# A change to a kernel

A Trainium2 kernel in raw Bass. Each change is traced through the code before it is run; then its result is given, and at the end why.

## The inputs

From the reference program:

~~~python
kernel_name = 'mk_gnn_preln_d4_gnn_r64_a3c9f1'
~~~

The reference program's inputs, by name, type and shape:

~~~text
x: float32 [100000, 16]
src: int32 [50000]
dst: int32 [50000]
edge_attr_2: float32 [50000, 2]
edge_type_8: int32 [50000]
edge_weight: float32 [50000]
L0_gnn_weight: float32 [4, 4, 16, 16]
L1_gnn_pre_w1: float32 [16, 256]
L1_gnn_pre_b1: float32 [256]
L1_gnn_pre_w2: float32 [256, 256]
L1_gnn_pre_b2: float32 [256]
L1_gnn_conv_w: float32 [256, 256]
L1_gnn_conv_b: float32 [256]
L1_gnn_post_w1: float32 [512, 256]
L1_gnn_post_b1: float32 [256]
L1_gnn_post_w2: float32 [256, 16]
L1_gnn_post_b2: float32 [16]
L2_gnn_W1: float32 [8, 16, 32]
L2_gnn_root1: float32 [16, 32]
L2_gnn_b1: float32 [32]
L2_gnn_W2: float32 [8, 32, 16]
L2_gnn_root2: float32 [32, 16]
L2_gnn_b2: float32 [16]
~~~

## The kernel

This version passes the check below. Parts that the changes do not touch are left out, as marked.

~~~python
from contextlib import ExitStack
import concourse.bass as bass
from concourse import mybir
P = 128
NODES, EDGES, F, F2, HID, RELS, BASIS, STEPS = 100000, 50000, 16, 32, 256, 8, 4, 4
NODE_PARTS = 125
NODE_COLS = NODES // NODE_PARTS
COLS = 392
SLOTS = COLS * P
GROUP, RING = 8, 7
BODY = GROUP * RING
TURNS = COLS // BODY
FULL_PARTS = EDGES // COLS
REST = EDGES - FULL_PARTS * COLS
REC = 8
# ... lines 16 to 22 stand in the diff
NG, NS = 4, 8
QUAD, MIDS = 4, 5
AHEAD = 6
KINDS = {"m": 0, "z": 1}
EPS = 1e-5
fp32, fp16, bf16, i32 = mybir.dt.float32, mybir.dt.float16, mybir.dt.bfloat16, mybir.dt.int32
ALU = mybir.AluOpType
ACT = mybir.ActivationFunctionType
AX = mybir.AxisListType.X
class Chain:
    def __init__(self, eng, sem, turn=None, per_turn=0, before=0):
        self.eng, self.sem, self.n = eng, sem, before
        self.turn, self.per_turn = turn, per_turn
    def do(self, ins):
        ins.then_inc(self.sem, 1)
        self.n += 1
        return self
    def sync(self):
        base = 0 if self.turn is None else self.turn * self.per_turn
        self.eng.wait_ge(self.sem, base + self.n)
class Phase:
# ... lines 44 to 46 left out
        self.nc, self.name, self.ctx, self.own = nc, name, ExitStack(), []
# ... lines 48 to 54 left out
    def sb(self, name, shape, dt=fp32):
        return self.ctx.enter_context(self.nc.sbuf_tensor(f"{self.name}_{name}", shape, dt))
    def ps(self, name, shape, dt=fp32):
        return self.ctx.enter_context(self.nc.psum_tensor(f"{self.name}_{name}", shape, dt))
    def sem(self, name):
        sem = self.ctx.enter_context(self.nc.semaphore(f"{self.name}_{name}"))
        self.own.append(sem.num)
        return sem
# ... lines 63 to 69 left out
        def _(sp):
            first = 0
            for n in range(1, len(nums) + 1):
                if n == len(nums) or nums[n] != nums[n - 1] + 1:
                    sp.sem_clear(range(nums[first], nums[n - 1] + 1))
                    first = n
class PoolRing:
    def __init__(self, ctx, nc, name="all"):
        self.sems = [ctx.enter_context(nc.semaphore(f"pool_dma_{name}{g}")) for g in range(2 * AHEAD + 4)]
        self.before = [0] * len(self.sems)
    def done(self, eng, slot, count):
        eng.wait_ge(self.sems[slot], self.before[slot] + count)
    def end_phase(self, slots, count):
# ... lines 83 to 89 stand in the diff
def turns(eng, body, count=TURNS):
    body(0, True)
    with eng.Fori(1, count) as t:
        body(t, False)
class NormSteps:
    def __init__(self, ph, nc, s, piece, add_table, out_table):
        N = NODE_PARTS
# ... lines 97 to 105 left out
        self.landed, self.used, self.own, self.centred, self.squared, self.varied, self.rooted, self.done, self.stored, self.tick = (
            ph.sem("norm_" + n) for n in ("landed", "used", "own", "centred", "squared", "varied", "rooted", "done", "stored", "tick"))
# ... lines 108 to 115 left out
    def dve(self, dve, i):
        nc, piece, OWN = self.nc, self.piece, 7
        x = self.s["x"][0:NODE_PARTS, bass.ds(i * (piece * F), piece * F)]
        by_node = lambda ap: ap.rearrange("p (n f) -> p n f", f=F)
        spread = lambda ap: ap.unsqueeze(2).to_broadcast([NODE_PARTS, piece, F])
# ... lines 121 to 123 left out
        def add():
            if self.src is not None:
                dve.wait_ge(self.landed, 32 * (i + 1))
                more = self.more[:].rearrange("p (n f) -> p n f", f=self.wide)
                if self.wide > F:
                    nc.vector.tensor_copy(self.s["place"][0:NODE_PARTS, bass.ds(i * piece, piece)], more[:, :, F])
# ... lines 130 to 136 left out
        def centre():
            dve.wait_ge(self.own, OWN * i + 2)
            wait(dve, self.done, i)
            nc.vector.tensor_tensor(by_node(self.cent[:]), by_node(x), spread(self.mean[:]), ALU.subtract).then_inc(self.centred, 1)
# ... lines 141 to 180 left out
def setup_phase(nc, d, s):
    with Phase(nc, "su") as ph:
# ... lines 183 to 189 left out
        loaded = {n: ph.sem("loaded_" + n) for n in ("src", "dst", "typ", "wts", "attr")}
        ring = s["ring"]
        rest = {n: g for g, n in enumerate(("after", "src", "dst", "typ", "wts", "attr"))}
        own, vown, tick = ph.sem("own"), ph.sem("vown"), ph.sem("tick")
        block = ph.block()
# ... lines 195 to 198 left out
        def whole(eng, n):
            tile, dram = flat[n]
            by_part(eng, tile[0:FULL_PARTS, :], dram[0:full].rearrange("(p j) -> p j", j=COLS), loaded[n])
        @block.gpsimd
        def _(pool):
            nc.gpsimd.memset(s["ident"][:], 0.0).then_inc(own, 1)
            nc.gpsimd.memset(tri[:], 1.0).then_inc(own, 1)
            nc.gpsimd.iota(iota_i[:], pattern=[[1, LO]], base=0, channel_multiplier=0).then_inc(masked, 1)
            nc.gpsimd.iota(row_i[:], pattern=[[0, 1]], base=0, channel_multiplier=1).then_inc(masked, 1)
            for m, n in enumerate(("dst", "src", "typ", "wts")):
                tile, dram = flat[n]
                pool.wait_ge(filled, m + 2)
                pool.sem_inc(tick, 1)
                if m == 0:
                    pool.dma_start(s["after"][FULL_PARTS - 1:FULL_PARTS, :],
                                   d["dst"][full:full + 2].rearrange("(p j) -> p j", p=1)).then_inc(ring.sems[rest["after"]], 16)
                pool.dma_start(tile[FULL_PARTS:FULL_PARTS + 1, 0:REST],
                               dram[full:EDGES].rearrange("(p j) -> p j", p=1)).then_inc(ring.sems[rest[n]], 16)
            pool.wait_ge(filled, 6)
            pool.sem_inc(tick, 1)
            pool.dma_start(attr[FULL_PARTS:FULL_PARTS + 1, 0:REST, :],
                           ea[full:EDGES, :].rearrange("(p j) w -> p j w", p=1)).then_inc(ring.sems[rest["attr"]], 16)
            pool.wait_ge(own, 2)
            nc.gpsimd.affine_select(out=s["ident"][:], in_=s["ident"][:], compare_op=ALU.not_equal, fill=1.0,
                                    base=0, pattern=[[-1, P]], channel_multiplier=1).then_inc(masked, 1)
            nc.gpsimd.affine_select(out=tri[:], in_=tri[:], compare_op=ALU.is_gt, fill=0.0,
                                    base=0, pattern=[[1, P]], channel_multiplier=-1).then_inc(masked, 1)
        @block.vector
        def _(dve):
# ... lines 228 to 239 left out
            dve.wait_ge(loaded["dst"], 32)
# ... lines 241 to 243 left out
            dve.wait_ge(loaded["src"], 32)
# ... lines 245 to 247 left out
            dve.wait_ge(loaded["typ"], 32)
            ring.done(dve, rest["typ"], 16)
            nc.vector.tensor_copy(s["rec_b"][:, :, 2], keys["typ"][:])
            dve.wait_ge(loaded["wts"], 32)
            ring.done(dve, rest["wts"], 16)
            nc.vector.tensor_copy(s["rec_a"][:, :, 2], wts[:])
            dve.wait_ge(loaded["attr"], 32)
# ... lines 255 to 259 left out
            nc.vector.tensor_copy(s["iota"][:], iota_i[:, 0:32])
# ... lines 261 to 265 left out
        def _(act):
            act.wait_ge(filled, 6)
            whole(act, "wts")
            by_part(act, attr[0:FULL_PARTS, :, :], ea[0:full, :].rearrange("(p j) w -> p j w", j=COLS), loaded["attr"])
        @block.sync
        def _(sp):
            sp.wait_ge(filled, 1)
            by_part(sp, s["after"][0:FULL_PARTS - 1, :], d["dst"][COLS:full].rearrange("(p j) -> p j", j=COLS)[:, 0:2], s["after_in"])
            for m, n in enumerate(("dst", "src", "typ")):
                sp.wait_ge(filled, m + 2)
                whole(sp, n)
            sp.wait_ge(loaded["attr"], 32)
            node_dma(sp, s["x"][0:NODE_PARTS, :], node_rows(d["x"]), s["x_in"])
    s["ring"].end_phase(range(6), 16)
def descent_phase(nc, s, flag, sorted_dst):
    with Phase(nc, "desc") as ph:
# ... lines 282 to 284 left out
        after = ph.sb("after", [P, 1])
        total_ps = ph.ps("total_ps", [P, 8])
        own, found, counted = (ph.sem(n) for n in ("own", "found", "counted"))
        block = ph.block()
        key = s["rec_b"][:, :, 0]
        @block.sync
        def _(sp):
            sp.dma_start(sorted_dst.rearrange("(p j) w -> p j w", j=COLS), s["rec_b"][:]).then_inc(s["dst_out"], 16)
# ... lines 293 to 296 left out
            c.do(nc.vector.tensor_copy(after[:], s["after"][:, 0:1]))
# ... lines 298 to 308 left out
        def _(pe):
            pe.wait_ge(found, 1)
            nc.tensor.matmul(total_ps[:, 0:1], s["ones16"][:], any16[:], start=True, stop=True).then_inc(counted, 1)
def histogram_phase(nc, s, name, rec, scratch):
    with Phase(nc, name) as ph:
# ... lines 314 to 316 left out
        width = {"lo_a": 16, "lo_b": 32, "hi_a": 16, "hi_b": 16}
# ... lines 318 to 327 left out
        own, taken, peown = ph.sem("own"), ph.sem("taken"), ph.sem("peown")
        split = {"lo": 32, "hi": 16}
        block = ph.block()
# ... lines 331 to 391 left out
        def _(sp):
            sp.wait_ge(taken, 2)
            sp.dma_start(scratch["lo"].rearrange("(a b) -> a b", a=16), count["lo"][:]).then_inc(peown, 16)
            sp.dma_start(scratch["hi"].rearrange("(a b) -> a b", a=16), count["hi"][:]).then_inc(peown, 16)
            sp.wait_ge(peown, 32)
            sp.dma_start(flat["lo"][:], scratch["lo"].partition_broadcast(P)).then_inc(flattened, 16)
            sp.dma_start(flat["hi"][:], scratch["hi"].partition_broadcast(P)).then_inc(flattened, 16)
            sp.wait_ge(flattened, 32)
# ... lines 400 to 413 left out
def sort_pass(nc, s, name, rec, minus_digit, base, buckets, out, first, aside=None, normed=None):
    NO, SHARE, NJ = 8, 4, 4
    with Phase(nc, name) as ph:
# ... lines 417 to 426 left out
        data = ph.sb("data", [P, RING, GROUP * REC])
# ... lines 428 to 431 left out
        placed, staged, turn_sem, own = ph.sem("placed"), ph.sem("staged"), ph.sem("turn"), ph.sem("own")
        ring = s["ring"]
# ... lines 434 to 438 left out
        block = ph.block()
# ... lines 440 to 445 left out
        def _(dve):
            nc.vector.tensor_scalar(digit[:], minus_digit[:].rearrange("p (n f) -> p n f", f=SHARE)[:, :, SHARE - 1], -1.0, None,
                                    ALU.mult).then_inc(made, 1)
            nc.vector.tensor_copy(seen[:, 0, :], base[:]).then_inc(seen_added, 1)
# ... lines 450 to 506 left out
        def _(pe):
            def sum_columns(t, first_turn):
                for k in range(BODY):
                    b = k % NO
                    if k >= NO or not first_turn:
                        pe.wait_ge(rank_read, t * BODY + k - NO + 1)
                    pe.wait_ge(seen_added, t * BODY + k + 1)
                    wait_hot(pe, t, k)
                    dst = sums[:, b, 0:buckets]
                    nc.tensor.matmul(dst, s["ones16"][:], seen[:, b, :], start=True, stop=False)
                    nc.tensor.matmul(dst, s["earlier16"][:], hot[:, b, :], start=False, stop=True).then_inc(summed, 1)
            turns(pe, sum_columns)
# ... lines 519 to 553 left out
            def _(sp):
                aside(sp)
        if norm:
            @block.sync
            def _(sp):
                norm.store(sp, 0)
                turns(sp, lambda t, first: norm.store(sp, t + 1))
                sp.wait_ge(norm.stored, 32 * (TURNS + 1))
        @block.gpsimd
        def _(pool):
            def move(t, first_turn):
                for g in range(RING):
# ... lines 566 to 569 left out
                    for k in range(GROUP):
                        pool.indirect_dma_start(
                            out=out, out_offset=bass.IndirectOffsetOnAxis(ap=place[:, g, k:k + 1], axis=0),
                            in_=data[:, g, k * REC:(k + 1) * REC], in_offset=None).then_inc(ring.sems[g], 16)
# ... lines 574 to 577 left out
def reload_phase(nc, s, name, rec, table):
    with Phase(nc, name) as ph:
        loaded, own = ph.sem("loaded"), ph.sem("own")
        ki = ph.sb("ki", [P, COLS], i32)
        block = ph.block()
        @block.sync
        def _(sp):
            sp.dma_start(rec[:], table.rearrange("(p j) w -> p j w", j=COLS)).then_inc(loaded, 16)
        @block.vector
        def _(dve):
            dve.wait_ge(loaded, 16)
            c = Chain(dve, own)
            c.do(nc.vector.tensor_copy(ki[:], rec[:, :, 0]))
            c.sync()
            c.do(nc.vector.tensor_scalar(ki[:], ki[:], LO_BITS, None, ALU.logical_shift_right))
            c.sync()
            c.do(nc.vector.tensor_scalar(s["minus_hi"][:], ki[:], -1.0, None, ALU.mult))
            c.sync()
# ... lines 596 to 598 left out
        block = ph.block()
        @block.sync
        def _(sp):
            sp.sem_inc(entered, 1)
        @block.gpsimd
        def _(pool):
            pool.wait_ge(entered, 1)
        @block.scalar
        def _(act):
            act.wait_ge(entered, 1)
        @block.vector
        def _(dve):
            dve.wait_ge(entered, 1)
        @block.tensor
        def _(pe):
            pe.wait_ge(entered, 1)
def sort_records(nc, s, n, rec, scratch, halfway, out, aside=None, normed=None):
    histogram_phase(nc, s, "hist_" + n, rec, scratch)
    sort_pass(nc, s, "low_" + n, rec, s["minus_lo"], s["base_lo"], LO, halfway, True, aside)
    reload_phase(nc, s, "reload_" + n, rec, halfway)
    sort_pass(nc, s, "high_" + n, rec, s["minus_hi"], s["base_hi"], HI, out, False, normed=normed)
def order_phase(nc, s, name, table, o, payload):
    with Phase(nc, name) as ph:
        rec = ph.sb("rec", [P, COLS, REC])
# ... lines 623 to 633 stand in the diff
            sp.wait_ge(cleared, 2)
            by_part(sp, before[1:P, :], rows[0:P - 1, COLS - 1, :], loaded)
            by_part(sp, after[0:P - 1, :], rows[1:P, 0, :], loaded)
        @block.vector
# ... lines 638 to 645 stand in the diff
            c.do(nc.vector.tensor_copy(o["other"][:], rec[:, :, 1]))
            for dst, field in payload:
                c.do(nc.vector.tensor_copy(dst, rec[:, :, field] if isinstance(field, int) else rec[:, :, field[0]:field[1]]))
            c.sync()
            c.do(nc.vector.tensor_copy(o["gather"][:, 0:COLS], o["other"][:]))
            c.do(nc.vector.tensor_tensor(o["same"][:, 1:COLS], key[:, 1:COLS], key[:, 0:COLS - 1], ALU.is_equal))
            c.do(nc.vector.tensor_tensor(open_[:, 0:COLS - 1], key[:, 0:COLS - 1], key[:, 1:COLS], ALU.is_equal))
            c.do(nc.vector.tensor_tensor(open_[:, COLS - 1:COLS], key[:, COLS - 1:COLS], after[:, 0:1], ALU.is_equal))
# ... lines 654 to 661 stand in the diff
            dve.sem_inc(flags, 1)
            dve.wait_ge(turned, 1)
            c.do(nc.vector.tensor_copy(o["cross"][:], flag_ps[:, 0, :]))
            c.do(nc.vector.tensor_copy(o["span"][:], flag_ps[:, 1, :]))
            c.sync()
        @block.tensor
        def _(pe):
            pe.wait_ge(flags, 1)
            nc.tensor.transpose(flag_ps[:, 0, :], flag[:, 0, :], s["ident"][:])
            nc.tensor.transpose(flag_ps[:, 1, :], flag[:, 1, :], s["ident"][:]).then_inc(turned, 1)
def scan_turn(nc, dve, own, o, msgs, width, t, first):
# ... lines 673 to 675 left out
    for f in range(width):
        before = 0.0 if first else msgs[:, bass.ds(t * BODY - 1, 1), f]
# ... lines 678 to 680 left out
def relation_weights(nc, dve, sem, s, kind, inverse, hot, weights, t):
    cols = bass.ds(t * BODY, BODY)
    wait(dve, sem, 2 * t)
    nc.vector.tensor_tensor(hot[:], s["iota"][:, 0:RELS].unsqueeze(1).to_broadcast([P, BODY, RELS]),
# ... lines 685 to 689 left out
def message_phase(nc, s, name, table, fin, o, wpad, weights, terms, fout, msgs, relation=None, keep=None, next_gather=None):
    per = P // fin
# ... lines 692 to 695 left out
    width = table.shape[1]
    with Phase(nc, name) as ph:
        idx = ph.sb("idx", [P, RING, GROUP], i32)
        rows = ph.sb("rows", [P, RING, GROUP * width])
# ... lines 700 to 706 left out
        staged, turned, copied = ph.sem("staged"), ph.sem("turned"), ph.sem("copied")
# ... lines 708 to 710 left out
        ring = s["ring"]
        block = ph.block()
        by_edge = lambda g: rows[:, g, :].rearrange("p (k f) -> p k f", f=width)
        @block.gpsimd
        def _(pool):
            def fetch(t, first):
                for g in range(RING):
                    pool.wait_ge(staged, RING * t + g + 1)
                    pool.sem_inc(tick, 1)
                    if not first:
                        if next_gather is None:
                            pool.wait_ge(turned, RING * (t - 1) + g + 1)
# ... lines 723 to 725 left out
                    for k in range(GROUP):
                        pool.indirect_dma_start(
                            out=rows[:, g, k * width:(k + 1) * width], out_offset=None, in_=table,
                            in_offset=bass.IndirectOffsetOnAxis(ap=idx[:, g, k:k + 1], axis=0)).then_inc(ring.sems[g], 16)
            turns(pool, fetch)
        @block.scalar
        def _(act):
            for g in range(RING):
                nc.scalar.copy(idx[:, g, :], gather[:, g * GROUP:(g + 1) * GROUP]).then_inc(staged, 1)
            def stage(t, first):
                for g in range(RING):
                    ring.done(act, g, 16 * GROUP * (t + 1))
                    nc.scalar.copy(idx[:, g, :], gather[:, bass.ds((t + 1) * BODY + g * GROUP, GROUP)]).then_inc(staged, 1)
                    if next_gather is not None:
                        if not first:
                            act.wait_ge(turned, RING * (t - 1) + g + 1)
                        nc.scalar.copy(packed[:, g, :].rearrange("p (k f) -> p k f", f=fin), by_edge(g)[:, :, 0:fin]).then_inc(placed, 1)
                        nc.scalar.copy(next_gather[:, bass.ds(t * BODY + g * GROUP, GROUP)], by_edge(g)[:, :, fin]).then_inc(placed, 1)
                    act.wait_ge(turned, RING * t + g + 1)
# ... lines 745 to 751 left out
        def _(pe):
            def multiply(t, first):
                for g in range(RING):
# ... lines 755 to 764 left out
                    last.then_inc(turned, 1)
# ... lines 766 to 803 left out
def second_relation_phase(nc, s, name, table, places, o, w, kept_rows, relation, msgs):
    terms, fin, fout = RELS, F2, F
    per, nt, nw, cpb = 4, 2, RELS * F, 4
    nb = GROUP // cpb
    with Phase(nc, name) as ph:
# ... lines 809 to 818 left out
        ring = s["ring"]
        block = ph.block()
        @block.gpsimd
        def _(pool):
            def fetch(t, first):
                for g in range(RING):
# ... lines 825 to 829 left out
                    for k in range(GROUP):
                        pool.indirect_dma_start(
                            out=sums[:, g, k * fin:(k + 1) * fin], out_offset=None, in_=table,
                            in_offset=bass.IndirectOffsetOnAxis(ap=idx[:, g, k:k + 1], axis=0)).then_inc(ring.sems[g], 16)
            turns(pool, fetch)
        @block.scalar
        def _(act):
            for g in range(RING):
                nc.scalar.copy(idx[:, g, :], places[:, g * GROUP:(g + 1) * GROUP]).then_inc(staged, 1)
            def stage(t, first):
                for g in range(RING):
                    ring.done(act, g, 16 * GROUP * (t + 1))
                    nc.scalar.copy(idx[:, g, :], places[:, bass.ds((t + 1) * BODY + g * GROUP, GROUP)]).then_inc(staged, 1)
                    act.wait_ge(mid_made, RING * t + g + 1)
                    if g > 0 or not first:
                        act.wait_ge(bank_full, nb * (RING * t + g))
                    nc.scalar.activation(mid_t[:], mid_ps[:, 0:nt * P], ACT.Relu, bias=w["bias1"][:, 0:1]).then_inc(mid_ok, 1)
            turns(act, stage)
# ... lines 848 to 893 left out
def carry_phase(nc, s, name, o, msgs, width):
    with Phase(nc, name) as ph:
        into = ph.sb("into", [F2, P])
        mult = ph.sb("mult", [F2, P])
# ... lines 898 to 900 left out
        own, scanned, turned, chained, back = (ph.sem(n) for n in ("own", "scanned", "turned", "chained", "back"))
        block = ph.block()
        w = width
        @block.vector
        def _(dve):
            c = Chain(dve, own)
# ... lines 907 to 911 left out
            dve.wait_ge(turned, 1)
# ... lines 913 to 925 left out
        def _(pe):
            pe.wait_ge(scanned, 1)
            nc.tensor.transpose(last_ps[0:w, 0:P], msgs[:, COLS - 1, 0:w], s["ident"][:]).then_inc(turned, 1)
            pe.wait_ge(chained, 1)
            nc.tensor.transpose(carry_ps[:, 0:w], carry_t[0:w, :], s["ident"][0:w, 0:w]).then_inc(back, 1)
def write_phase(nc, s, name, o, parts, width, table, beside=None):
    with Phase(nc, name) as ph:
        idx = ph.sb("idx", [P, RING, GROUP], i32)
        data = ph.sb("data", [P, RING, GROUP * width])
        staged, tick = ph.sem("staged"), ph.sem("tick")
        ring = s["ring"]
        block = ph.block()
# ... lines 938 to 940 left out
        def _(act):
            def stage(t, first):
                for g in range(RING):
                    if not first:
                        ring.done(act, g, 16 * GROUP * t)
                    col = bass.ds(t * BODY + g * GROUP, GROUP)
                    nc.scalar.copy(idx[:, g, :], o["write"][:, col]).then_inc(staged, 1)
                    for msgs, at, wide in parts:
                        nc.scalar.copy(data[:, g, :].rearrange("p (k w) -> p k w", w=width)[:, :, at:at + wide],
                                       msgs[:, col, :]).then_inc(staged, 1)
            turns(act, stage)
        @block.gpsimd
        def _(pool):
            def put(t, first):
                for g in range(RING):
                    pool.wait_ge(staged, (1 + len(parts)) * (RING * t + g + 1))
                    pool.sem_inc(tick, 1)
# ... lines 958 to 965 stand in the diff
    s["ring"].end_phase(range(RING), 16 * GROUP * TURNS)
def norm_phase(nc, s, name, add_table, out_table, place):
    PIECE = 100
    W = PIECE * F
    NP = NODE_COLS // PIECE
    N = NODE_PARTS
    with Phase(nc, name) as ph:
        wa, wh = (F if t is None else t.shape[1] for t in (add_table, out_table))
        add = ph.sb("add", [N, 2, PIECE * wa])
# ... lines 975 to 978 left out
        own, centred, squared, varied, rooted, done = (ph.sem(n) for n in ("own", "centred", "squared", "varied", "rooted", "done"))
# ... lines 980 to 982 left out
        block = ph.block()
# ... lines 984 to 988 left out
        def _(sp):
            for i in range(NP):
                if src is not None:
                    if i >= 2:
                        sp.wait_ge(used, i - 1)
                    node_dma(sp, add[:, i % 2, :], src[:, i * PIECE * wa:(i + 1) * PIECE * wa], landed[i % 2])
        @block.vector
        def _(dve):
            c = Chain(dve, own)
            def centre(i):
# ... lines 999 to 1010 left out
                nc.vector.tensor_tensor(by_node(cent[:, i % 2, :]), by_node(x), spread(mean[:]),
                                        ALU.subtract).then_inc(centred, 1)
# ... lines 1013 to 1056 left out
def basis_phase(nc, s, attr, basis, place):
    B = BASIS
    with Phase(nc, "hat") as ph:
# ... lines 1060 to 1063 left out
        numbered = ph.sem("numbered")
        own, set_, far, near = ph.sem("own"), ph.sem("set"), ph.sem("far"), ph.sem("near")
        block = ph.block()
        @block.vector
        def _(dve):
            dve.wait_ge(numbered, 1)
            nc.vector.tensor_copy(place, place_i[:])
            for u in range(B):
                nc.vector.memset(shift[:, u:u + 1], 1.0 - u * 2.0 / (B - 1)).then_inc(set_, 1)
            dve.wait_ge(near, 1)
            nc.vector.tensor_tensor(basis[:].rearrange("p e (u v) -> p e u v", v=B),
                                    hat[:, 0, :, :].unsqueeze(3).to_broadcast([P, COLS, B, B]),
                                    hat[:, 1, :, :].unsqueeze(2).to_broadcast([P, COLS, B, B]), ALU.mult).then_inc(own, 1)
            dve.wait_ge(own, 1)
        @block.gpsimd
        def _(pool):
            nc.gpsimd.iota(place_i[:], pattern=[[1, COLS]], base=1, channel_multiplier=COLS).then_inc(numbered, 1)
        @block.scalar
        def _(act):
            act.wait_ge(set_, B)
            for a in range(2):
                for u in range(B):
                    nc.scalar.activation(away[:, a, :, u], attr[:, :, a], ACT.Abs, bias=shift[:, u:u + 1]).then_inc(far, 1)
            act.wait_ge(far, 2 * B)
            nc.scalar.activation(hat[:], away[:], ACT.Relu, bias=s["ones"][:, 0:1], scale=-(B - 1) / 2.0).then_inc(near, 1)
def pad_phase(nc, name, tiles, places):
    with Phase(nc, name) as ph:
        zeroed, loaded = ph.sem("zeroed"), ph.sem("loaded")
        block = ph.block()
        @block.vector
        def _(dve):
            for tile in tiles:
                nc.vector.memset(tile, 0.0).then_inc(zeroed, 1)
        @block.sync
        def _(sp):
            sp.wait_ge(zeroed, len(tiles))
            for place, source in places:
                sp.dma_start(place, source).then_inc(loaded, 16)
            if places:
                sp.wait_ge(loaded, 16 * len(places))
# ... lines 1104 to 1113 left out
        self.eng, self.own, self.done = eng, own, done
# ... lines 1115 to 1125 left out
def split_phase(nc, name, rows, width, loads, out, copies, ones=None):
    with Phase(nc, name) as ph:
        full = ph.sb("full", [rows, width])
        parts = ph.sb("parts", [rows, 3, width], bf16)
        loaded, own, split, laid = (ph.sem(n) for n in ("loaded", "own", "split", "laid"))
        block = ph.block()
        @block.sync
        def _(sp):
            for columns, source in loads:
                sp.dma_start(full[:, columns], source).then_inc(loaded, 16)
            sp.wait_ge(split, 1)
            for n in range(copies):
                sp.dma_start(out[rows * n:rows * (n + 1), :], parts[:, n % 3, :]).then_inc(laid, 16)
            sp.wait_ge(laid, 16 * copies)
        @block.vector
        def _(dve):
            if ones is not None:
                nc.vector.memset(ones, 1.0)
            dve.wait_ge(loaded, 16 * len(loads))
            c = Chain(dve, own)
            for n in range(3):
                c.do(nc.vector.tensor_copy(parts[:, n, :], full[:]))
                c.sync()
                if n < 2:
                    c.do(nc.vector.tensor_tensor(full[:], full[:], parts[:, n, :], ALU.subtract))
                    c.sync()
            dve.sem_inc(split, 1)
def fold_phase(nc, s, d, w):
    H2 = HID // P
    with Phase(nc, "fold") as ph:
# ... lines 1156 to 1163 left out
        loaded, turned, copied, made, own = (ph.sem(n) for n in ("loaded", "turned", "copied", "made", "own"))
        block = ph.block()
# ... lines 1166 to 1170 left out
        def _(sp):
            for tile, m in mats:
                sp.dma_start(tile, m.rearrange("(h p) o -> p h o", p=P)).then_inc(loaded, 16)
            for tile, v in vecs:
                for h in range(H2):
                    sp.dma_start(tile[:, h:h + 1], v[h * P:(h + 1) * P].rearrange("(p a) -> p a", a=1)).then_inc(loaded, 16)
            sp.wait_ge(loaded, 16 * (4 + 4 * H2))
        @block.tensor
        def _(pe):
            pe.wait_ge(loaded, 16 * (4 + 4 * H2))
# ... lines 1181 to 1183 left out
            last.then_inc(turned, 1)
# ... lines 1185 to 1198 left out
        def _(dve):
            dve.wait_ge(turned, 1)
            nc.vector.tensor_copy(pre_t[:], turn_ps[:]).then_inc(copied, 1)
            dve.wait_ge(made, 1)
            for m, n in enumerate(("msg", "self")):
                nc.vector.tensor_copy(w[n][:], prod_ps[n][:])
                nc.vector.tensor_tensor(w[n + "_b"][:], bias_ps[:, m * H2:(m + 1) * H2], bias[n][:], ALU.add)
def slot(q):
    return 2 * (q % QUAD) + q // QUAD
def fetch_rows(pool, ring, table, rows, numbers, kind, c):
    b, e = c % AHEAD, KINDS[kind]
    for k in range(CHUNK):
        pool.indirect_dma_start(
            out=rows[:, b, e, k * F:(k + 1) * F], out_offset=None, in_=table,
            in_offset=bass.IndirectOffsetOnAxis(ap=numbers[:, c * CHUNK + k:c * CHUNK + k + 1], axis=0)).then_inc(ring.sems[2 * b + e], 16)
def node_mlp_phase(nc, s, w, add_table, table, out, tiles, edge_rows):
    N, W, WO = NODE_PARTS, NCHUNK * F, NCHUNK * (F + 1)
# ... lines 1216 to 1220 left out
    PUT = 2 * AHEAD + 2
    with Phase(nc, "nmlp") as ph:
# ... lines 1223 to 1229 left out
        res_rows = ph.sb("res_rows", [N, 2, WO])
        rows_ps, hid_ps, mid_ps = ph.ps("rows_ps", [P, 2, 1024], bf16), ph.ps("hid_ps", [P, 2, 512]), ph.ps("mid_ps", [P, 2, 512])
        res_ps, back_ps = ph.ps("res_ps", [P, 512]), ph.ps("back_ps", [P, 512])
        turned, rows_ok, hid_made, hid_ok = ph.sem("turned"), ph.sem("rows_ok"), ph.sem("hid_made"), ph.sem("hid_ok")
        mid_made, mid_ok, added, res_ok = ph.sem("mid_made"), ph.sem("mid_ok"), ph.sem("added"), ph.sem("res_ok")
        back, back_ok, tick = ph.sem("back"), ph.sem("back_ok"), ph.sem("tick")
        split, own, cleared = ph.sem("split"), ph.sem("own"), ph.sem("cleared")
        landed = [ph.sem(f"landed{b}") for b in range(2)]
        ring = s["ring"]
        block = ph.block()
# ... lines 1240 to 1258 left out
        def _(pe):
            def transpose(u):
# ... lines 1261 to 1267 left out
                last.then_inc(turned, 1)
# ... lines 1269 to 1316 left out
        def _(act):
            def copy(u):
                act.wait_ge(turned, u + 1)
# ... lines 1320 to 1352 left out
        def _(dve):
            splits = Split(dve, own, split)
            def start_split(c):
                dve.wait_ge(landed[c % 2], 32 * (c // 2 + 1))
                wait(dve, turned, NS * (c - 1))
# ... lines 1358 to 1364 left out
            nc.vector.memset(res_rows[:], 0.0).then_inc(cleared, 1)
# ... lines 1366 to 1369 left out
            dve.wait_ge(cleared, 1)
# ... lines 1371 to 1392 left out
        def _(pool):
            ahead = [(kind, c) for c in range(AHEAD) for kind in "mz"]
            first = PACE * PIECES // NS - 1
            for c in range(CHUNKS):
                pool.wait_ge(back_ok, c + 1)
                pool.sem_inc(tick, 1)
                pool.dma_start(dst[:, c * WO:(c + 1) * WO], res_rows[:, c % 2, :]).then_inc(ring.sems[PUT + c % 2], 16)
# ... lines 1400 to 1408 left out
def tile_order_phase(nc, s, name, o, flats, same_flat, tiles, first_numbers):
    Q, B = 98, COLS // 98
    with Phase(nc, name) as ph:
# ... lines 1412 to 1415 left out
        made, out, landed, turned, own, numbered = (ph.sem(n) for n in ("made", "out", "landed", "turned", "own", "numbered"))
        number = ph.sb("number", [P, CHUNK], i32)
        block = ph.block()
        @block.gpsimd
        def _(pool):
            nc.gpsimd.iota(number[:], pattern=[[P, CHUNK]], base=1, channel_multiplier=1).then_inc(numbered, 1)
        @block.vector
        def _(dve):
            c = Chain(dve, own)
            c.do(nc.vector.tensor_scalar(clamped[:], o["key"][:], float(NODES - 1), None, ALU.min))
            c.do(nc.vector.tensor_copy(same16[:, 1:COLS], o["same"][:, 1:COLS]))
            c.do(nc.vector.tensor_copy(same16[:, 0:1], o["goes_on"][:]))
            c.sync()
            dve.sem_inc(made, 1)
            dve.wait_ge(turned, 1)
            for a in range(3):
                nc.vector.tensor_copy(tiles[a][:], turned_ps[:, a, 0:COLS])
            dve.wait_ge(numbered, 1)
            nc.vector.tensor_copy(first_numbers[:], number[:])
        @block.sync
        def _(sp):
            sp.wait_ge(made, 1)
            for a, src in enumerate((o["other"], clamped, o["write"])):
                sp.dma_start(flats[a].rearrange("(p j) -> p j", j=COLS), src[:]).then_inc(out, 16)
            sp.dma_start(same_flat.rearrange("(p j) -> p j", j=COLS), same16[:]).then_inc(out, 16)
            sp.wait_ge(out, 64)
            for a in range(3):
                sp.dma_start(back[:, a, :, :], flats[a].rearrange("(b q p) -> q b p", q=Q, p=P)).then_inc(landed, 16)
            sp.wait_ge(landed, 48)
        @block.tensor
        def _(pe):
            pe.wait_ge(landed, 48)
            for a in range(3):
                for b in range(B):
                    last = nc.tensor.transpose(turned_ps[:, a, b * Q:(b + 1) * Q], back[:, a, b, :], s["ident"][0:Q, 0:Q])
            last.then_inc(turned, 1)
def edge_mlp_phase(nc, s, w, table, tiles, same_flat, out, rows):
# ... lines 1453 to 1455 left out
    PUT = 2 * AHEAD
    units = [(kind, c, q) for c in range(NC) for kind in "mz" for q in range(Q)]
    order = {unit: u for u, unit in enumerate(units)}
    with Phase(nc, "emlp") as ph:
# ... lines 1460 to 1466 left out
        res_rows = ph.sb("res_rows", [P, 2, CHUNK * (F + 1)])
        rows_ps, hid_ps, mid_ps = ph.ps("rows_ps", [P, 2, 1024], bf16), ph.ps("hid_ps", [P, 2, 512]), ph.ps("mid_ps", [P, 2, 512])
        res_ps, back_ps = ph.ps("res_ps", [P, 512]), ph.ps("back_ps", [P, 512])
        tick, turned, rows_ok = ph.sem("tick"), ph.sem("turned"), ph.sem("rows_ok")
# ... lines 1471 to 1473 left out
        own = {n: ph.sem("own_" + n) for n in KINDS}
        same_in = ph.sem("same_in")
        ring = s["ring"]
        block = ph.block()
# ... lines 1478 to 1480 left out
        def _(sp):
            for c in range(NC):
                wait(sp, scanned, Q * c)
                sp.dma_start(same[:], same_flat[c * E:(c + 1) * E].partition_broadcast(P)).then_inc(same_in, 16)
        @block.gpsimd
        def _(pool):
            def put(c):
                b = c % 2
                pool.wait_ge(back_ok, c + 1)
                pool.sem_inc(tick, 1)
# ... lines 1491 to 1498 stand in the diff
                fetch_rows(pool, ring, table, rows, tiles[KINDS[kind]], kind, c)
            fetch("m", AHEAD)
            for c in range(NC):
                if c + AHEAD < NC:
                    fetch("z", c + AHEAD)
                if c >= 1:
                    put(c - 1)
# ... lines 1506 to 1508 left out
            for b in range(2):
                ring.done(pool, PUT + b, ROUND * (NC // 2))
        @block.tensor
        def _(pe):
            def transpose(kind, c, q):
# ... lines 1514 to 1520 left out
                last.then_inc(turned, 1)
# ... lines 1522 to 1579 left out
        def _(act):
            def copy(u):
                act.wait_ge(turned, u + 1)
# ... lines 1583 to 1606 left out
        def _(dve):
            splits = {n: Split(dve, own[n], split[n]) for n in KINDS}
            def start_split(kind, c):
                b, e = c % AHEAD, KINDS[kind]
                ring.done(dve, 2 * b + e, ROUND * (c // AHEAD + 1))
                if c > 0:
                    dve.wait_ge(turned, order[kind, c - 1, Q - 1] + 1)
# ... lines 1614 to 1669 left out
def count_beside(nc, s, o, kind, inverse, ph, block):
    R = RELS
    hot = ph.sb("hot", [P, COLS, R])
    seen = ph.sb("seen", [P, COLS, R])
    after = ph.sb("after", [P, COLS])
    in_last = ph.sb("in_last", [P, COLS])
    own_count = ph.sb("own_count", [P, COLS])
    into, mult, carry_t = ph.sb("into", [R, P]), ph.sb("mult", [R, P]), ph.sb("carry_t", [R, P])
    carry = ph.sb("carry", [P, R])
    edge_ps, carry_ps = ph.ps("edge_ps", [R, 512]), ph.ps("carry_ps", [P, 512])
    own, ready, turned, chained, back = (ph.sem("count_" + n) for n in ("own", "ready", "turned", "chained", "back"))
    @block.vector
    def _(dve):
        c = Chain(dve, own)
        c.do(nc.vector.tensor_tensor(hot[:], s["iota"][:, 0:R].unsqueeze(1).to_broadcast([P, COLS, R]),
                                     kind[:].unsqueeze(2).to_broadcast([P, COLS, R]), ALU.is_equal))
        c.do(nc.vector.tensor_copy(after[:, 0:COLS - 1], o["same"][:, 1:COLS]))
        c.do(nc.vector.memset(after[:, COLS - 1:COLS], 0.0))
        c.do(nc.vector.tensor_scalar(in_last[:], o["key"][:], o["key"][:, COLS - 1:COLS], None, ALU.is_equal))
# ... lines 1689 to 1696 left out
        dve.wait_ge(turned, 1)
# ... lines 1698 to 1716 left out
        dve.wait_ge(turned, 2)
# ... lines 1718 to 1736 left out
    def _(pe):
        for n in range(2):
            pe.wait_ge(ready, n + 1)
            col = COLS - 1 if n == 0 else 0
            nc.tensor.transpose(edge_ps[:, 0:P], seen[:, col, :], s["ident"][:]).then_inc(turned, 1)
            pe.wait_ge(chained, n + 1)
            nc.tensor.transpose(carry_ps[:, 0:R], carry_t[:], s["ident"][0:R, 0:R]).then_inc(back, 1)
def relation_node_phase(nc, s, w, table, sums_table, out_table):
# ... lines 1745 to 1748 left out
    with Phase(nc, "nrel") as ph:
# ... lines 1750 to 1761 left out
        turned, rows_ok, sums_turned, mid_made = (ph.sem(n) for n in ("turned", "rows_ok", "sums_turned", "mid_made"))
        mid_out, mid_sum, mid_ok = (ph.sem(n) for n in ("mid_out", "mid_sum", "mid_ok"))
        out_made, out_ok, back = (ph.sem(n) for n in ("out_made", "out_ok", "back"))
        x_own, x_done, own, centred, squared = (ph.sem(n) for n in ("x_own", "x_done", "own", "centred", "squared"))
# ... lines 1766 to 1769 left out
        block = ph.block()
# ... lines 1771 to 1809 left out
        def _(pool):
            def pack(t, first):
                for k in range(R5):
                    pool.wait_ge(landed[k], 64 * (t + 1))
                    if not first:
                        pool.wait_ge(sums_turned, R5 * (t - 1) + k + 1)
                    pool.sem_inc(pool_tick, 1)
                    nc.gpsimd.tensor_copy(by_node(packed_rows[:, k, :]), rows_by_node(k)[:, :, 0:F])
                    nc.gpsimd.tensor_copy(packed_sums[:, k, :].rearrange("p (n f) -> p n f", f=F2),
                                          sums_by_node(k)[:, :, 0:F2]).then_inc(packed, 1)
            turns(pool, pack, NT)
        @block.tensor
        def _(pe):
            def turn_rows(t, k):
# ... lines 1824 to 1829 left out
                last.then_inc(turned, 1)
# ... lines 1831 to 1877 left out
        def _(act):
            def copy_rows(t, k):
                c = R5 * t + k
                act.wait_ge(turned, c + 1)
# ... lines 1882 to 1923 left out
        def _(dve):
# ... lines 1925 to 1929 left out
            def centre(t, k):
# ... lines 1931 to 1943 left out
                nc.vector.tensor_tensor(by_node(cent[:, k, :]), by_node(x), spread(mean[:]), ALU.subtract).then_inc(centred, 1)
# ... lines 1945 to 1981 left out
def propagate_phase(nc, s, name, table, gather, weight, o, msgs, next_gather=None):
    width = F if next_gather is None else F + 1
    with Phase(nc, name) as ph:
# ... lines 1985 to 1987 left out
        ring = s["ring"]
        block = ph.block()
        @block.gpsimd
        def _(pool):
            def fetch(t, first):
                for g in range(RING):
# ... lines 1994 to 1998 left out
                    for k in range(GROUP):
                        pool.indirect_dma_start(
                            out=rows[:, g, k * width:(k + 1) * width], out_offset=None, in_=table,
                            in_offset=bass.IndirectOffsetOnAxis(ap=idx[:, g, k:k + 1], axis=0)).then_inc(ring.sems[g], 16)
            turns(pool, fetch)
        @block.scalar
        def _(act):
            for g in range(RING):
                nc.scalar.copy(idx[:, g, :], gather[:, g * GROUP:(g + 1) * GROUP]).then_inc(staged, 1)
            def stage(t, first):
                for g in range(RING):
                    ring.done(act, g, 16 * GROUP * (t + 1))
                    nc.scalar.copy(idx[:, g, :], gather[:, bass.ds((t + 1) * BODY + g * GROUP, GROUP)]).then_inc(staged, 1)
            turns(act, stage)
        @block.vector
        def _(dve):
            def scale(t, first):
                for g in range(RING):
                    ring.done(dve, g, 16 * GROUP * (t + 1))
                    col = bass.ds(t * BODY + g * GROUP, GROUP)
                    row = rows[:, g, :].rearrange("p (k f) -> p k f", f=width)
# ... lines 2020 to 2027 left out
def keep_phase(nc, name, msgs, table):
    with Phase(nc, name) as ph:
        stored = ph.sem("stored")
        block = ph.block()
        @block.sync
        def _(sp):
            sp.dma_start(table[1:1 + SLOTS, :].rearrange("(p j) f -> p j f", j=COLS), msgs).then_inc(stored, 16)
            sp.wait_ge(stored, 16)
def finish_phase(nc, s, table, out):
    PARTS, N = 5, NODE_PARTS
    W = NODE_COLS * F // PARTS
    with Phase(nc, "fin") as ph:
        add = ph.sb("add", [N, PARTS, W])
        summed, stored = ph.sem("summed"), ph.sem("stored")
        landed = [ph.sem(f"landed{i}") for i in range(PARTS)]
        block = ph.block()
        src, dst = node_rows(table), node_rows(out)
        @block.sync
        def _(sp):
            for i in range(PARTS):
                node_dma(sp, add[:, i, :], src[:, i * W:(i + 1) * W], landed[i])
            for i in range(PARTS):
                sp.wait_ge(summed, i + 1)
                node_dma(sp, dst[:, i * W:(i + 1) * W], add[:, i, :], stored)
            sp.wait_ge(stored, 32 * PARTS)
        @block.vector
        def _(dve):
            for i in range(PARTS):
                dve.wait_ge(landed[i], 32)
                nc.vector.tensor_tensor(add[:, i, :], s["x"][0:N, i * W:(i + 1) * W], add[:, i, :], ALU.add).then_inc(summed, 1)
# ... lines 2058 to 2064 stand in the diff
    sums2 = internal("sums2", (SLOTS + 1, F2))
    scratch = {"lo": internal("count_lo", (LO,)), "hi": internal("count_hi", (HI,))}
    sorted_once, sorted_src, sorted_dst = (internal(n, (SLOTS, REC)) for n in ("sorted_once", "sorted_src", "sorted_dst"))
    flats = [internal(f"flat{a}", (SLOTS,)) for a in range(3)]
    same_flat = internal("same_flat", (SLOTS,), bf16)
    with ctx:
        def sb(name, shape, dt=fp32, to=ctx):
            return to.enter_context(nc.sbuf_tensor(name, shape, dt))
        Phase.spent.clear()
        s = dict(ring=PoolRing(ctx, nc), ident=sb("ident", [P, P]), ident16=sb("ident16", [P, P], bf16), ones=sb("ones", [P, 1]), iota=sb("iota", [P, 32]), x=sb("x_nodes", [P, NODE_COLS * F]),
                 zero_tables=[tables[n] for n in ("agg0", "agg23", "y4")], zero_rows=[t[0:1, :] for t in steps + [sums2]])
        s["place"] = sb("place", [P, NODE_COLS])
        orders = []
        for n in "ba":
            orders.append(dict(
                same=sb(n + "_same", [P, COLS]),
                first=sb(n + "_first", [P, COLS]), write=sb(n + "_write", [P, COLS]),
                gather=sb(n + "_gather", [P, COLS + BODY], i32), goes_on=sb(n + "_goes_on", [P, 1]),
# ... lines 2083 to 2086 left out
        by_dst.update(key=sb("b_key", [P, COLS]), other=sb("b_other", [P, COLS]))
        early = ctx.enter_context(ExitStack())
        by_src.update(key=sb("a_key", [P, COLS], fp32, early), other=sb("a_other", [P, COLS], fp32, early))
        attr = sb("attr", [P, COLS, 2], fp32, early)
        with ExitStack() as part:
            t = lambda name, shape, dt=fp32: sb(name, shape, dt, part)
            s.update(zero=t("zero", [P, 3400]), iota16=t("iota16", [P, LO], fp16), earlier16=t("earlier16", [P, P], fp16), ones16=t("ones16", [P, P], fp16),
                     rec_a=t("rec_a", [P, COLS, REC]), rec_b=t("rec_b", [P, COLS, REC]), minus_lo=t("minus_lo", [P, COLS]),
                     minus_hi=t("minus_hi", [P, COLS]), row=t("row", [P, 1]),
                     base_lo=t("base_lo", [P, LO], fp16), base_hi=t("base_hi", [P, HI], fp16), after=t("after", [P, 2], i32),
# ... lines 2097 to 2099 left out
            flag = t("flag", [1, 1], i32)
            descent_phase(nc, s, flag, sorted_dst)
            zeroed = part.enter_context(nc.semaphore("zeroed"))
            sort_records(nc, s, "a", s["rec_a"], scratch, sorted_once, sorted_src, lambda sp: zero_tables(sp, s, zeroed), tables["h0"])
# ... lines 2104 to 2143 left out
            node_mlp_phase(nc, s, w, tables["agg0"], tables["h1"], tables["mlp"], tiles, edge_rows)
# ... lines 2145 to 2207 left out
~~~

## The check

Each version is built for the chip and then run in the instruction-level simulator with its race detector on. The run must end, and the outputs must be finite and agree with the reference within bounds. A version can fail by a data race, a semaphore race, a deadlock, NaN or inf, wrong values, a read of memory that it has not written, or a refusal by the build. The simulator fills memory that was never written with NaN and refuses most reads of bytes that still belong to an earlier tile.

## Change 1, to the kernel above

~~~diff
--- before.py
+++ after.py
@@ -16,7 +16,6 @@
 LO_BITS = 9
 LO, HI = 1 << LO_BITS, 256
 PAD_KEY = 196 << LO_BITS
-SKIP = 1000000
 CHUNK = 28
 CG, CS = 4, 7
 NCHUNK = 32
@@ -83,7 +82,7 @@
         for g in slots:
             self.before[g] += count
 def node_rows(dram):
-    return dram.rearrange("(p j) f -> p (j f)", p=NODE_PARTS)
+    return dram[0:NODES].rearrange("(p j) f -> p (j f)", p=NODE_PARTS)
 def node_dma(eng, out, in_, sem):
     eng.dma_start(out[0:112], in_[0:112]).then_inc(sem, 16)
     eng.dma_start(out[112:NODE_PARTS], in_[112:NODE_PARTS]).then_inc(sem, 16)
@@ -623,11 +622,15 @@
         before, after = ph.sb("before", [P, REC]), ph.sb("after", [P, REC])
         key = o["key"]
         open_ = ph.sb("open", [P, COLS])
+        spare_i, spare = ph.sb("spare_i", [P, COLS], i32), ph.sb("spare", [P, COLS])
         flag = ph.sb("flag", [P, 2, F2])
         flag_ps = ph.ps("flag_ps", [F2, 2, P])
-        cleared, loaded, own, flags, turned = (ph.sem(n) for n in ("cleared", "loaded", "own", "flags", "turned"))
+        cleared, loaded, own, flags, turned, numbered = (ph.sem(n) for n in ("cleared", "loaded", "own", "flags", "turned", "numbered"))
         block = ph.block()
         rows = table.rearrange("(p j) w -> p j w", j=COLS)
+        @block.gpsimd
+        def _(pool):
+            nc.gpsimd.iota(spare_i[:], pattern=[[1, COLS]], base=NODES, channel_multiplier=COLS).then_inc(numbered, 1)
         @block.sync
         def _(sp):
             sp.dma_start(rec[:], rows).then_inc(loaded, 16)
@@ -638,8 +641,10 @@
         def _(dve):
             nc.vector.memset(before[:], -1.0).then_inc(cleared, 1)
             nc.vector.memset(after[:], -1.0).then_inc(cleared, 1)
+            dve.wait_ge(numbered, 1)
+            c = Chain(dve, own)
+            c.do(nc.vector.tensor_copy(spare[:], spare_i[:]))
             dve.wait_ge(loaded, 80)
-            c = Chain(dve, own)
             c.do(nc.vector.memset(o["gather"][:, COLS:], 0))
             c.do(nc.vector.tensor_copy(key[:], rec[:, :, 0]))
             c.do(nc.vector.memset(o["same"][:, 0:1], 0.0))
@@ -654,8 +659,11 @@
             c.do(nc.vector.tensor_scalar(o["first"][:], key[:], key[:, 0:1], None, ALU.is_equal))
             c.do(nc.vector.tensor_tensor(o["goes_on"][:], key[:, 0:1], before[:, 0:1], ALU.is_equal))
             c.sync()
-            c.do(nc.vector.scalar_tensor_tensor(out=o["write"][:], in0=open_[:], scalar=float(SKIP), in1=key[:],
-                                                op0=ALU.mult, op1=ALU.add))
+            c.do(nc.vector.tensor_tensor(spare[:], spare[:], key[:], ALU.subtract))
+            c.sync()
+            c.do(nc.vector.tensor_tensor(spare[:], spare[:], open_[:], ALU.mult))
+            c.sync()
+            c.do(nc.vector.tensor_tensor(o["write"][:], spare[:], key[:], ALU.add))
             c.do(nc.vector.tensor_copy(flag[:, 0, :], o["goes_on"][:].to_broadcast([P, F2])))
             c.do(nc.vector.tensor_copy(flag[:, 1, :], o["first"][:, COLS - 1:COLS].to_broadcast([P, F2])))
             c.sync()
@@ -958,8 +966,7 @@
                     for k in range(GROUP):
                         pool.indirect_dma_start(
                             out=table, out_offset=bass.IndirectOffsetOnAxis(ap=idx[:, g, k:k + 1], axis=0),
-                            in_=data[:, g, k * width:(k + 1) * width], in_offset=None,
-                            bounds_check=NODES - 1, oob_is_err=False).then_inc(ring.sems[g], 16)
+                            in_=data[:, g, k * width:(k + 1) * width], in_offset=None).then_inc(ring.sems[g], 16)
             turns(pool, put)
             for g in range(RING):
                 ring.done(pool, g, 16 * GROUP * TURNS)
@@ -1491,8 +1498,7 @@
                 for k in range(CHUNK):
                     pool.indirect_dma_start(
                         out=out, out_offset=bass.IndirectOffsetOnAxis(ap=tiles[2][:, c * CHUNK + k:c * CHUNK + k + 1], axis=0),
-                        in_=res_rows[:, b, k * (F + 1):(k + 1) * (F + 1)], in_offset=None,
-                        bounds_check=NODES - 1, oob_is_err=False).then_inc(ring.sems[PUT + b], 16)
+                        in_=res_rows[:, b, k * (F + 1):(k + 1) * (F + 1)], in_offset=None).then_inc(ring.sems[PUT + b], 16)
             def fetch(kind, c):
                 pool.wait_ge(split[kind], c - AHEAD + 1)
                 pool.sem_inc(tick, 1)
@@ -2058,7 +2064,7 @@
 def graph_kernel(nc, d, out):
     ctx = ExitStack()
     internal = lambda name, shape, dt=fp32: nc.dram_tensor(name, shape, dt, kind="Internal").ap()
-    tables = {n: internal("t_" + n, (NODES, w)) for n, w in
+    tables = {n: internal("t_" + n, (NODES + (SLOTS if n in ("agg0", "mlp", "agg23", "y4") else 0), w)) for n, w in
               (("h0", F), ("agg0", F + 1), ("h1", F), ("mlp", F + 1), ("h2", F + 1), ("agg23", F2 + F),
                ("y0", F + 1), ("y4", F))}
     steps = [internal(f"step{n}", (SLOTS + 1, F)) for n in range(STEPS - 1)]
~~~

### Trace

1. The diff, in order.
   - `SKIP` is removed.
   - `node_rows` slices `dram[0:NODES]`.
   - `order_phase` gains `spare_i` (i32 [128,392]), `spare` (fp32 [128,392]), a semaphore `numbered` and a gpsimd iota. `Chain(dve, own)` moves up, and one vector copy is added before `dve.wait_ge(loaded, 80)`.
   - `o["write"]` is made by subtract, multiply and add in place of one `scalar_tensor_tensor`.
   - `write_phase` and `edge_mlp_phase` lose `bounds_check=NODES - 1, oob_is_err=False` on their scatters.
   - Tables agg0, mlp, agg23 and y4 grow from 100000 to 100000 + 50176 = 150176 rows.

2. Leftover uses of `SKIP`. The only printed use was `scalar=float(SKIP)`, and the diff replaces it. No other printed line names it.

3. `node_rows` on each kind of tensor. For `d["x"]` and `out`, which `node_rows(d["x"])` and `node_rows(out)` already split into 125 parts of 800, `[0:NODES]` is the whole. For agg0 it gives 125 × (800·17) over the first 100000 rows, as before. `finish_phase` reads y4 as `node_rows(table)`, so the tail rows stay unread there. The bodies of `zero_tables`, the norm sources and `dst` in `node_mlp_phase` are left out. Whether each goes through `node_rows` cannot be seen; a direct 125-way split of 150176 rows would not divide. The printed lines show no such split.

4. Is the iota legal, and is it ordered with its reader? It writes i32 SBUF from gpsimd, the form of `place_i` in `basis_phase` with another base. The largest value is 100000 + 127·392 + 391 = 150175. The writer does `.then_inc(numbered, 1)` and the vector engine does `dve.wait_ge(numbered, 1)` before `tensor_copy(spare[:], spare_i[:])`. `numbered` comes from `ph.sem`, so it joins the phase's own list as its neighbours do. It has one increment and one waiter.

5. Can the moved Chain upset `own`? It starts at n = 0 on `own`, and the copy makes 1. Every later `do` adds one increment and one count, and `sync` waits for the full n. The `cleared` memsets still come first, and `numbered` depends on no vector work, so sync's `cleared` wait is met and no cycle forms.

6. The arithmetic chain. `spare` is copied, then several `c.sync()` calls pass before it is read; `key` is also synced earlier (`c.sync()` precedes the `is_equal` lines). `open_` is written by two `do`s, and the `c.sync()` just before the subtract covers both. Then come subtract, sync, multiply, sync, add. The Trainium skill's vector page says the drain does not make a same-engine read-after-write safe and a semaphore wait does; here each of the two links has one. In-place `tensor_tensor` works element for element at the same address. `flag` copies read `goes_on` and `first`, synced already. The last `c.sync()` covers `write`.

7. Values. With open 0, write = 0·(…) + key = key. With open 1, write = spare − key + key = NODES + slot. All magnitudes are below 2^24, so fp32 is exact. Slot 0 gives 100000 and the last gives 150175, below 150176, so removing the bound leaves every index inside, provided key is too. Real keys are below 100000. The pad key is `196 << 9` = 100352, also inside.

8. Who writes row 100352? There are 176 slots past the 50000 edges. They sort to the end, slots 50000 to 50175, in partition 127, columns 216 to 391. All but the last equal their successor, so they go to spare rows. The last compares with `after` of partition 127, which keeps -1.0, so it is closed and keeps write = 100352. Formerly the bounds check dropped it. Now it lands in the spare row of slot 352, partition 0, column 352. Is that row written twice? Only if slot 352 is open, meaning sorted key[352] equals key[353]. Otherwise slot 352 writes its own node row.

9. If slot 352 is open, is the pair ordered in `write_phase`? Column 352 is t = 6, g = 2, k = 0; column 391 is t = 6, g = 6, k = 7. Between them stand only `staged` waits for g = 3 to 6. Those need ring completions of turn 5, not the turn-6 completion of g = 2. The DMA page says two DMAs on one engine are not ordered, so nothing orders those two writes. The row itself is never read by the printed readers, so no value suffers; only a race report could follow, and only for that key coincidence. With 50000 edges over 100000 nodes, uniform keys would make roughly 21 in 100 slots open. The input distribution is not printed.

10. The same pair in `edge_mlp_phase`. Slot 352 is tile column 352 // 128 = 2, chunk 0; slot 50175 is column 391, chunk 13. Chunks 0 and 13 use `res_rows` buffers 0 and 1. The reuse waits are in left-out lines, so the order between them is not shown; the same condition on slot 352 applies.

11. Other repeated rows. Spare rows are distinct, one per slot; closed real slots have distinct keys, one per run; within one DMA column 391 no partition's spare is 100352, since 100352 − 100391 is negative. So the only possible repeat is the one above.

12. Do the formerly dropped rows now carry unwritten data? In `write_phase` the parts copy whole `GROUP` columns into `data` for every partition before `staged` reaches `(1 + len(parts)) * (...)`. In `edge_mlp_phase` the source slice of `res_rows` is the same as before. The values for pads come from padded inputs whose fills are left out; they end in rows no printed line reads.

13. Scatter completion. Each DMA still adds 16 to its ring semaphore, so `16 * GROUP * TURNS` = 16·8·7 = 896 stands. In `write_phase` the index tiles are i32 from `nc.scalar.copy`, exact at these values.

14. Space. `order_phase` grows by 2·1568 = 3136 bytes per partition. The full sum cannot be formed because of left-out allocations. The visible large ones (x 51200, zero 13600, three record tiles of 12544) lie far below 208 KiB.

15. Weighing. Ordering inside `order_phase`, the index range and the readers' slice all close. The riskiest new access is the pad's write to row 100352, closed by data unless slot 352 is open. A race there is possible but not certain, and touches a dead row. The next risk is an unseen split of an enlarged table. The forecast is that the version most likely passes, with a data race the likeliest alternative.

Verdict before the run: it passes the check (chance of passing: 71 in 100).

### Result

The version failed with a data race.

~~~text
RaceCondition: Single-core race (core 0)
WRITE(t_agg23) without proper synchronization with prior op WRITE(t_agg23) that updates pool_dma_all2 to 7520, but this WRITE only waited on pool_dma_all2 >= 7504. Both are SDMA packets (numbered per (queue, engine) ring, over the whole run, in the order their producers registered them): prior is packet #3911 on SWDGE queue 0 (qPoolDynamic) engine 0; current is packet #3950 on SWDGE queue 0 (qPoolDynamic) engine 15: different SDMA engines of one queue, and nothing but a waited semaphore orders packets across engines. Remedy: wait the earlier DMA's semaphore before issuing the later one, or kee [cut]
Prior Instruction I-40089 :  PL DMACopy out=[dt.float32@t_agg23_set:[[48, 150176], [1, 48]]] in=[dt.float32@write23_data_set+768:[[2688, 128], [1, 48]], dt.int32@write23_idx_set+16:[[56, 128], [1, 1]], R[Pool_last_index_40087]] queue=qPoolDynamic mode=Copy oob_is_err=True cce_op=AluOpType.bypass single_packet=False ant_dge_precooked=False  update:S[pool_dma_all2]+=16
Current Instruction I-40230 :  PL DMACopy out=[dt.float32@t_agg23_set:[[48, 150176], [1, 48]]] in=[dt.float32@write23_data_set+2640:[[2688, 128], [1, 48]], dt.int32@write23_idx_set+55:[[56, 128], [1, 1]], R[Pool_last_index_40228]] queue=qPoolDynamic mode=Copy oob_is_err=True cce_op=AluOpType.bypass single_packet=False ant_dge_precooked=False  update:S[pool_dma_all6]+=16
~~~

## Trying a fix

Step 9 found it: `idx+16` is g = 2, k = 0, and `idx+55` is g = 6, k = 7, waiting only for 7504 where the prior write reaches 7520. The `-1.0` in `after` leaves the last pad closed. The repair must send it to its own spare row, which also cures step 10.

~~~diff
--- before.py
+++ after.py
@@ -641,5 +641,5 @@
         def _(dve):
             nc.vector.memset(before[:], -1.0).then_inc(cleared, 1)
-            nc.vector.memset(after[:], -1.0).then_inc(cleared, 1)
+            nc.vector.memset(after[:], float(PAD_KEY)).then_inc(cleared, 1)
             dve.wait_ge(numbered, 1)
             c = Chain(dve, own)
~~~

Only partition 127 keeps the memset value, so its pad key 100352 now equals `after`, `open_` is 1 and `write` is 150175, inside 150176 rows. Spare rows are then one per slot, and node rows stay below 100000. Neither counts nor space change. `open_` feeds only `write` in this phase. The remaining risk is y4 or a left-out access to an enlarged table that the first race hid; it is modest. Chance of passing: 86 in 100.

The patched version passed the check.

The run confirms that closing the last padding slot was the fault behind the race. The patched version was not run on a chip. The patch cures it and gives up neither an overlap nor a part of the change. "The repair must send it to its own spare row" is too strong: keeping 100352 out of the spare rows would do. `edge_mlp_phase` scatters by the same `write` values, so no second place needs mending.

## Why change 1 failed

The rule comes from the Trainium skill's DMA page: the same queue or engine does not order the writes of two DMAs, a waited completion semaphore does, so two scatters in flight may not name the same row. Before the change `bounds_check=NODES - 1` dropped both writes, the padding key's and the open slot's, so neither reached the table.

On a chip the two writes would also be unordered, but no printed line reads that row, so the harm is the checker's alone; not run.

The trace in hindsight. Steps 8 and 9 reached the exact pair and found that nothing orders it. Step 15 went wrong: "closed by data unless slot 352 is open" treats an uncontrolled input as a closing line.

Step 9 priced one draw: about 21 in 100 for uniform keys is right. But `for n in "ba"` builds two orders, each sorted by its own key. If both orders feed such a scatter, which the left-out calls do not show, two independent draws give about 38 in 100, before any skew in the edges. The inputs are not printed, so the race could not be called certain. No printed line of the change keeps `PAD_KEY` apart from `NODES` plus a slot number, however, and that overlap of ranges showed before the run.

Step 15 also gave weight to an unseen split of an enlarged table, which the patched version, with tables of the same enlarged size, does not bear out. The coincidence of step 10 is gone from the patched version too, since no slot there has `write` = 100352 except slot 352 when it is open.

To carry over. When a scatter loses its bounds check and its dropped rows get spare rows, compare the spare range with every other index that the check used to drop, sentinel keys included. Where no waited completion semaphore stands between the two writes and both can be in flight, an overlap that needs only a repeated key is an open race, even on a row that nothing reads.
